# State-space convolution, then a gated feed-forward layer with indexed low-rank adapters

A Trainium2 kernel in raw Bass, and a series of changes to it. Each change is traced through the code, then its result is given.

The kernel first builds convolution taps for 32 channels and applies them to `xr` as Toeplitz matmuls over 16 channel pairs, copying the result into `x` where the length mask is set. Sixteen tiles of four batch rows then go through a gated layer and a down projection, each with low-rank adapters that `idx` selects per row. Most float32 operands of these layers are split into a `float32r` top part on ACT and a remainder on DVE or Pool, and PE sums products of these parts. Rows are reordered by DVE transposes and stores to `hrow` and `xrow`, which the sync queue loads back. The five engine queues each run `tiles`, with the first two tiles peeled as `k == 0` and `k == 1`, and counting semaphores order every buffer.

## The inputs

The reference program's inputs, by name, type and shape:

~~~text
x: float32 [64, 32, 512]
itok_B_8_3872: int32 [64]
itok_B_2_6: int32 [64]
L0_cond_log_dt: float32 [32]
L0_cond_C: float32 [32, 64, 2]
L0_cond_log_A_real: float32 [32, 64]
L0_cond_A_imag: float32 [32, 64]
L0_cond_D: float32 [32]
L1_cond_W_gate: float32 [1376, 512]
L1_cond_W_up: float32 [1376, 512]
L1_cond_W_down: float32 [512, 1376]
L1_cond_A_gate: float32 [1, 16, 16, 512]
L1_cond_B_gate: float32 [1, 16, 1376, 16]
L1_cond_A_up: float32 [1, 16, 16, 512]
L1_cond_B_up: float32 [1, 16, 1376, 16]
L1_cond_A_down: float32 [1, 16, 16, 1376]
L1_cond_B_down: float32 [1, 16, 512, 16]
~~~

## The kernel

This version passes the check below. Parts that the changes do not touch are left out, as marked.

~~~python
from contextlib import ExitStack
import concourse.bass as bass
from concourse import mybir
F32 = mybir.dt.float32
F32R = mybir.dt.float32r
I32 = mybir.dt.int32
ALU = mybir.AluOpType
ACT = mybir.ActivationFunctionType
P = 128
NB, NH, NL = 64, 32, 512
KB = NL // P
NM = 64
NF = 1376
FB = -(-NF // P)
Q = 32
FLAST = NF - (FB - 1) * P
R = 16
BT = 4
NT = NB // BT
LR = BT * R
CH = [(0, 512), (512, 512), (1024, NF - 1024)]
NC = len(CH)
BLK = [(0, 4), (4, 4), (8, 3)]
WG = 2 * NF
AW = KB * 2 * R
DW = FB * R
DA_W = 288
DB_W = NL - DA_W
RC = 4
PAIRS = NH // 2
PA, PB = 32, 16
HG = 8
NG = NH // HG
LOG2E, LN2_HI = 1.4426950408889634, 0.693359375
LN2_LO = 0.6931471805599453 - LN2_HI
PI = 3.141592653589793
PI_HI = 3.140625
PI_LO = PI - PI_HI
MAGIC = 12582912.0
ABS_BITS = 0x7FFFFFFF
SCALE = 0.5
N_PRM = 6
def chunk_col(c, up):
    return 2 * CH[c][0] + up * CH[c][1]
def program(nc, xT, xr, wgu, wd, atab, dtab, btab, bdtab, prm, lens, idx, out):
    top = ExitStack()
    with top:
        def sem(name):
            return top.enter_context(nc.semaphore(name))
        def sb(scope, name, shape, dt=F32):
            return scope.enter_context(nc.sbuf_tensor(name, shape, dt))
        xrow = nc.dram_tensor("xrow", (2 * P, NL), F32, kind="Internal")
        hrow = nc.dram_tensor("hrow", (FB * P, P), F32, kind="Internal")
        kpad = nc.dram_tensor("kpad", (NH, P + NL), F32, kind="Internal")
# ... lines 55 to 116 left out
        ps_g = [top.enter_context(nc.psum_tensor(f"ps_g{i}", [P, 512], F32)) for i in range(2)]
        ps_u = [top.enter_context(nc.psum_tensor(f"ps_u{i}", [P, 512], F32)) for i in range(2)]
        ps_da = top.enter_context(nc.psum_tensor("ps_da", [P, 512], F32))
        ps_db = top.enter_context(nc.psum_tensor("ps_db", [P, 512], F32))
        ps_x = [top.enter_context(nc.psum_tensor(f"ps_x{i}", [P, 512], F32)) for i in range(2)]
# ... lines 122 to 142 left out
        ag_ok = sem("ag_ok")
        b_in, d_in = sem("b_in"), sem("d_in")
        bd_in = sem("bd_in")
        b_hi, b_lo = sem("b_hi"), sem("b_lo")
        bd_hi, bd_lo = sem("bd_hi"), sem("bd_lo")
        ad_hi, ad_lo = sem("ad_hi"), sem("ad_lo")
        xt_ok, xhi_ok, xlo_ok = sem("xt_ok"), sem("xhi_ok"), sem("xlo_ok")
        a_ps, tm_ok, thi_ok, tlo_ok = sem("a_ps"), sem("tm_ok"), sem("thi_ok"), sem("tlo_ok")
        g_ps, u_ps, silu_ok, act_ok = sem("g_ps"), sem("u_ps"), sem("silu_ok"), sem("act_ok")
        hsq_ok, ht_ps, hthi_ok, htlo_ok = sem("hsq_ok"), sem("ht_ps"), sem("hthi_ok"), sem("htlo_ok")
        h_in = [sem(f"h_in{c}") for c in range(NC)]
        h_out = [sem(f"h_out{c}") for c in range(NC)]
        ad_ps = sem("ad_ps")
        xsq_ok, xrow_out, y_in, y_last = sem("xsq_ok"), sem("xrow_out"), sem("y_in"), sem("y_last")
        down_ps, td_ok, td_ps, tdhi_ok, tdlo_ok = (sem("down_ps"), sem("td_ok"), sem("td_ps"), sem("tdhi_ok"),
                                                   sem("tdlo_ok"))
        y_ps, y_ok, y_out = sem("y_ps"), sem("y_ok"), sem("y_out")
        def wait(eng, s, v):
            if not isinstance(v, int) or v > 0:
                eng.wait_ge(s, v)
        def tiles(eng, body):
            body(0, 0, 0, False)
            body(0, 1, 1, False)
            with eng.Fori(1, NT // 2 - 1) as a:
                body(a, 0, 2, False)
                body(a, 1, 2, False)
            body(NT // 2 - 1, 0, 2, False)
            body(NT // 2 - 1, 1, 2, True)
# ... lines 171 to 180 left out
        NP_GU = KB * NC
        NP_POOL = 2 * KB
        w_in = [sem(f"w_in{n}") for n in range(len(pieces))]
        w_top, w_rem_pool, w_rem_dve = sem("w_top"), sem("w_rem_pool"), sem("w_rem_dve")
        DT, NAR, DAR, DAI = 8, 9, 10, 11
        def taps_rows(g):
            return bass.AP(tensor=kpad, offset=g * HG * (P + NL) + P, ap=[[PB, PA], [P + NL, HG], [1, PB]])
        def shifted_taps(pair):
            return bass.AP(tensor=kpad, offset=pair * (2 * (P + NL)) + 1, ap=[[1, P], [P + NL, 2], [1, NL]])
        block = top.enter_context(nc.Block())
        @block.sync
        def _(sp):
            def load_piece(n):
                sp.dma_start(pieces[n][1], pieces[n][0]).then_inc(w_in[n], 16)
            def load_x(g, half):
                h0, nh = g * HG + half * (HG // 2), HG // 2
                w = KB * NB
                sp.dma_start(x[:, h0:h0 + nh, :, :].rearrange("p h k b -> p (h k b)"),
                             xT[:, h0 * w:(h0 + nh) * w]).then_inc(x_in[g], 16)
            def store_taps(g):
                sp.wait_ge(k_ready, g + 1)
                sp.dma_start(taps_rows(g), k_sb[:, g, :, :]).then_inc(k_out[g], 16)
            def load_toep(pair, slot, group):
                sp.wait_ge(k_out[group], 16)
                wait(sp, conv_ps, pair - RC + 1)
                sp.dma_start(toep[:, slot, :, :], shifted_taps(pair)).then_inc(toep_in[slot], 16)
            def load_um(pair, slot, first):
                if not first:
                    sp.wait_ge(conv_ps, pair - RC + 1)
                sp.dma_start(um[:, slot, :], xr[bass.ds(pair * P, P), :]).then_inc(um_in[slot], 16)
            def indices(a, q):
                return [sp.value_load(idx_sb[0:1, bass.ds((2 * a + q) * BT + b, 1)], min_val=0, max_val=15)
                        for b in range(BT)]
            def load_a(t, ids):
                wait(sp, ag_ok, t)
                for b in range(BT):
                    src = atab[bass.ds(ids[b], 1), :, :].rearrange("a p n -> (a p) n")
                    sp.dma_start(a_raw[:, b, :], src).then_inc(a_in, 16)
            def load_ad(t, ids):
                wait(sp, ad_lo, t)
                for b in range(BT):
                    src = dtab[bass.ds(ids[b], 1), :, :].rearrange("a p n -> (a p) n")
                    sp.dma_start(ad_raw[:, b, :], src).then_inc(d_in, 16)
            sp.dma_start(prm_sb[:, :, :], prm.rearrange("p (a h) -> p a h", a=N_PRM)).then_inc(prm_in, 16)
            sp.dma_start(len_i[:, :], lens.partition_broadcast(P)).then_inc(len_in, 16)
            sp.dma_start(idx_sb[0:1, :], idx.partition_broadcast(1)).then_inc(idx_in, 16)
            sp.wait_ge(consts, 1)
            sp.dma_start(kpad.ap()[:, 0:P], zeros[:, :]).then_inc(zero_out, 16)
            for pair in range(RC):
                load_um(pair, pair, True)
            load_x(0, 0)
            load_x(0, 1)
            for n in range(2 * KB):
                load_piece(n)
            sp.wait_ge(idx_in, 16)
            ids0 = indices(0, 0)
            sp.wait_ge(zero_out, 16)
            store_taps(0)
            load_piece(2 * KB)
            for pair in range(RC):
                load_toep(pair, pair, 0)
            for n in range(2 * KB + 1, NP_GU):
                load_piece(n)
            load_x(1, 0)
            store_taps(1)
            load_x(1, 1)
            load_x(2, 0)
            for pair in range(RC, 2 * RC):
                load_um(pair, pair - RC, False)
                load_toep(pair, pair - RC, 1)
                if pair == RC:
                    load_x(2, 1)
                if pair >= RC + 2:
                    store_taps(pair - RC)
                    load_x(3, pair - RC - 2)
            def load_b(t, ids):
                wait(sp, u_ps, NC * t)
                for up in range(2):
                    for b in range(BT):
                        src = btab[bass.ds(ids[b], 1), up * R:(up + 1) * R, :].rearrange("a r n -> (a r) n")
                        sp.dma_start(b_raw[up * LR + b * R:up * LR + (b + 1) * R, :], src).then_inc(b_in, 16)
            def load_bd(t, ids):
                wait(sp, bd_lo, t)
                for b in range(BT):
                    src = bdtab[bass.ds(ids[b], 1), :, :].rearrange("a r n -> (a r) n")
                    sp.dma_start(bd_raw[b * R:(b + 1) * R, :], src).then_inc(bd_in, 16)
            def store_x(t, slot):
                sp.wait_ge(xsq_ok, t + 1)
                for part in range(P // Q):
                    src = x_sq[part * Q:(part + 1) * Q, :].rearrange("q (k j p) -> q k j p", p=Q, k=KB)
                    into = bass.AP(tensor=xrow, offset=slot * P * NL + part * Q,
                                   ap=[[NL, Q], [P, KB], [Q * NL, P // Q], [1, Q]])
                    sp.dma_start(into, src).then_inc(xrow_out, 16)
            def load_y(t, slot, into):
                wait(sp, y_out, 16 * t)
                sp.dma_start(into, xrow.ap()[slot * P:(slot + 1) * P, :]).then_inc(y_in, 16)
            def store(t):
                sp.wait_ge(y_ok, 2 * t + 2)
                sp.dma_start(out[bass.ds(t * P, P), :], y_sb[:, :]).then_inc(y_out, 16)
            for pair in range(2 * RC, PAIRS):
                load_um(pair, pair % RC, False)
                load_toep(pair, pair % RC, pair // RC)
                if pair == 2 * RC:
                    load_a(0, ids0)
                if pair == 2 * RC + 1:
                    sp.wait_ge(mask_done, KB + 1)
                    load_b(0, ids0)
            for n in range(NP_GU, len(pieces)):
                load_piece(n)
            load_ad(0, ids0)
            load_bd(0, ids0)
            store_x(0, 0)
            def store_h(t, c):
                col, w = CH[c]
                sp.wait_ge(hsq_ok, NC * t + c + 1)
                for part in range(P // Q):
                    rows = x_sq if c == 1 else h_sq
                    src = rows[part * Q:(part + 1) * Q, 0:w].rearrange("q (f t) -> q f t", t=Q)
                    into = bass.AP(tensor=hrow, offset=col * P + part * Q, ap=[[P, Q], [Q * P, w // Q], [1, Q]])
                    sp.dma_start(into, src).then_inc(h_out[c], 16)
            def load_h(t, c):
                f0, nf = BLK[c]
                full = nf if c < NC - 1 else nf - 1
                sp.wait_ge(h_out[c], 16 * (P // Q) * (t + 1))
                src = bass.AP(tensor=hrow, offset=f0 * P * P, ap=[[P, P], [P * P, full], [1, P]])
                sp.dma_start(h_raw[c % 2][:, 0:full, :], src).then_inc(h_in[c], 16)
                if full < nf:
                    sp.dma_start(h_raw[c % 2][0:FLAST, full, :],
                                 hrow.ap()[(f0 + full) * P:(f0 + full) * P + FLAST, :]).then_inc(h_in[c], 16)
            y_end = h_raw[0][:, :, :].rearrange("p f n -> p (f n)")
            def body(a, q, k, last):
                t = 2 * a + q
                na, nq = (a, 1) if q == 0 else (a + 1, 0)
                if not last:
                    ids = indices(na, nq)
                    load_a(t + 1, ids)
                    store_h(t, 0)
                    store_h(t, 1)
                    load_h(t, 0)
                    store_h(t, 2)
                    load_b(t + 1, ids)
                    load_h(t, 1)
                    store_x(t + 1, nq)
                    load_ad(t + 1, ids)
                    load_h(t, 2)
                if last:
                    sp.wait_ge(htlo_ok, (NC + 1) * t)
                    sp.wait_ge(xrow_out, 16 * (P // Q) * NT)
                    sp.dma_start(y_end, xrow.ap()[q * P:(q + 1) * P, :]).then_inc(y_last, 16)
                if k > 0:
                    store(t - 1)
                if not last:
                    load_bd(t + 1, ids)
                    load_y(t, q, y_sb[:, :])
            tiles(sp, body)
            for half in range(2):
                c = slice(0, DA_W) if half == 0 else slice(DA_W, NL)
                sp.wait_ge(y_ok, 2 * (NT - 1) + half + 1)
                sp.dma_start(out[(NT - 1) * P:NT * P, c], y_end[:, c]).then_inc(y_out, 16)
            sp.wait_ge(y_out, 16 * (NT + 1))
        @block.gpsimd
        def _(pool):
            nc.gpsimd.memset(zeros[:, :], 0.0).then_inc(consts, 1)
            nc.gpsimd.iota(lvec[:, 0:PA], pattern=[[PB, PA]], base=0, channel_multiplier=0,
                           allow_small_or_imprecise_dtypes=True).then_inc(consts, 1)
            nc.gpsimd.iota(lvec[:, PA:PA + PB], pattern=[[1, PB]], base=0, channel_multiplier=0,
                           allow_small_or_imprecise_dtypes=True).then_inc(consts, 1)
            nc.gpsimd.iota(lcol[:, :], pattern=[[P, KB]], base=0, channel_multiplier=1,
                           allow_small_or_imprecise_dtypes=True).then_inc(consts, 1)
            nc.gpsimd.memset(half_pi[:, :], PI / 2).then_inc(consts, 1)
            nc.gpsimd.memset(ident[:, :], 0.0).then_inc(ident_s, 1)
            pool.wait_ge(ident_s, 1)
            nc.gpsimd.affine_select(out=ident[:, :], in_=ident[:, :], compare_op=ALU.not_equal, fill=1.0, base=0,
                                    pattern=[[-1, P]], channel_multiplier=1).then_inc(ident_s, 1)
            nc.gpsimd.memset(amask[:, :], SCALE).then_inc(amask_ok, 1)
            pool.wait_ge(amask_ok, 1)
            for h in range(2):
                v = amask[h * LR:(h + 1) * LR, :]
                nc.gpsimd.affine_select(out=v, in_=v, compare_op=ALU.is_ge, fill=0.0, base=0,
                                        pattern=[[-R, BT]], channel_multiplier=1).then_inc(amask_ok, 1)
            pool.wait_ge(amask_ok, 3)
            for h in range(2):
                v = amask[h * LR:(h + 1) * LR, :]
                nc.gpsimd.affine_select(out=v, in_=v, compare_op=ALU.is_ge, fill=0.0, base=R - 1,
                                        pattern=[[R, BT]], channel_multiplier=-1).then_inc(amask_ok, 1)
            def rem_part(n):
                pool.wait_ge(w_top, n + 1)
                nc.gpsimd.tensor_tensor(pieces[n][3], pieces[n][1], pieces[n][2].bitcast(F32),
                                        ALU.subtract).then_inc(w_rem_pool, 1)
            def pack_a(t):
                src = a_raw[:, :, :].rearrange("p b (k r) -> p k b r", r=R)
                nc.gpsimd.tensor_copy(a_gu[:, :, :, :], src).then_inc(ag_ok, 1)
            pool.wait_ge(k_ready, NG)
            for n in range(KB):
                rem_part(n)
            pool.wait_ge(a_in, 16 * BT)
            pack_a(0)
            for n in range(KB, NP_POOL):
                rem_part(n)
            def body(a, q, k, last):
                if not last:
                    t = 2 * a + q + 1
                    pool.wait_ge(xsq_ok, t)
                    pool.wait_ge(xlo_ok, t)
                    pool.wait_ge(a_ps, t)
                    pool.wait_ge(a_in, 16 * BT * (t + 1))
                    pool.wait_ge(x1_ok, PAIRS)
                    nc.gpsimd.tensor_copy(xt[:, :, :].rearrange("p k (h b) -> p k h b", b=BT),
                                          x[:, :, :, bass.ds(t * BT, BT)].rearrange("p h k b -> p k h b")
                                          ).then_inc(xt_ok, 1)
                    pack_a(t)
            tiles(pool, body)
        @block.scalar
        def _(act):
            def top_part(n):
                act.wait_ge(w_in[n], 16)
                nc.scalar.copy(pieces[n][2], pieces[n][1]).then_inc(w_top, 1)
            def magnitudes(g):
                for h in range(g * HG, (g + 1) * HG):
                    ins = nc.scalar.activation(gg[:, g, h - g * HG, :], lvec[:, :], ACT.Exp, scale=small[:, DAR, h:h + 1])
                ins.then_inc(mag_done, 1)
            def trig(g):
                s = g % 2
                act.wait_ge(trig_in, g + 1)
                if g >= 2:
                    act.wait_ge(k_ps, g - 1)
                nc.scalar.activation(e1[0:NM, s, :, :], ab[0:NM, s, :, :], ACT.Sin, bias=half_pi[0:NM, :],
                                     scale=-1.0).then_inc(trig_done, 1)
                nc.scalar.activation(e1[NM:P, s, :, :], rr[NM:P, s, :, :], ACT.Sin).then_inc(trig_done, 1)
                nc.scalar.activation(e2[0:NM, s, :, :], rr[0:NM, s, :, 0:PA], ACT.Sin).then_inc(trig_done, 1)
                nc.scalar.activation(e2[NM:P, s, :, :], ab[NM:P, s, :, 0:PA], ACT.Sin, bias=half_pi[NM:P, :],
                                     scale=-1.0).then_inc(trig_done, 1)
# ... lines 413 to 431 left out
            for n in range(4, NP_GU):
                top_part(n)
            def x_hi_part(t):
                act.wait_ge(xt_ok, t + 2)
                act.wait_ge(g_ps, NC * (t - 1) + 1)
                nc.scalar.copy(x_hi[:, :, :], xt[:, :, :]).then_inc(xhi_ok, 1)
            def b_hi_part(t):
                act.wait_ge(b_in, 16 * 2 * BT * (t + 1))
                wait(act, u_ps, NC * t)
                nc.scalar.copy(b_top[:, :], b_raw[:, :]).then_inc(b_hi, 1)
            act.wait_ge(k_ready, NG)
            b_hi_part(0)
            def ht_hi_part(t, c):
                f0, nf = BLK[c]
                raw, full = h_raw[c % 2], nf if c < NC - 1 else nf - 1
                act.wait_ge(h_in[c], 16 * (1 + nf - full) * (t + 1))
                wait(act, down_ps, NC * (t - 1) + c + 1)
                nc.scalar.copy(ht_hi[:, f0:f0 + full, :], raw[:, 0:full, :]).then_inc(hthi_ok, 1)
                if full < nf:
                    nc.scalar.copy(ht_hi[0:FLAST, f0 + full, :], raw[0:FLAST, full, :]).then_inc(hthi_ok, 1)
            def turned_hi_part(c):
                f0, nf = BLK[c]
                ps, full = ps_turn[c], nf if c < NC - 1 else nf - 1
                act.wait_ge(ht_ps, c + 1)
                nc.scalar.copy(ht_hi[:, f0:f0 + full, :],
                               ps[:, 0:full * P].rearrange("p (f t) -> p f t", t=P)).then_inc(hthi_ok, 1)
                if full < nf:
                    nc.scalar.copy(ht_hi[0:FLAST, f0 + full, :], ps[0:FLAST, full * P:nf * P]).then_inc(hthi_ok, 1)
            def ad_hi_part(t):
                act.wait_ge(d_in, 16 * BT * (t + 1))
                wait(act, down_ps, NC * t)
                nc.scalar.copy(wd_hi[:, :, NL:NL + LR].rearrange("p f (b r) -> p f b r", r=R),
                               ad_raw[:, :, :].rearrange("p b (f r) -> p f b r", r=R)).then_inc(ad_hi, 1)
            def bd_hi_part(t):
                act.wait_ge(bd_in, 16 * BT * (t + 1))
                wait(act, y_ps, t)
                nc.scalar.copy(bd_spl[0:LR, :], bd_raw[:, :]).then_inc(bd_hi, 1)
            def body(a, q, k, last):
                t = 2 * a + q
                def silu(c):
                    n = NC * t + c
                    act.wait_ge(g_ps, n + 1)
                    if last:
                        wait(act, ht_ps, c)
                    else:
                        wait(act, hsq_ok, n)
                    w = CH[c][1]
                    nc.scalar.activation(h_act[:, 0:w], ps_gate[c][:, 0:w], ACT.Silu).then_inc(silu_ok, 1)
                if k > 1:
                    td_hi_part(t - 2)
                if k > 0:
                    ht_hi_part(t - 1, 1)
                    b_hi_part(t)
                    bd_hi_part(t - 1)
                    ht_hi_part(t - 1, 2)
                else:
                    for n in range(NP_GU, NP_GU + 3):
                        top_part(n)
                act.wait_ge(tm_ok, t + 1)
                nc.scalar.copy(t_hi[:, :], t_m[:, :, :].rearrange("p h b -> p (h b)")).then_inc(thi_ok, 1)
                for c in range(NC):
                    silu(c)
                    if last:
                        turned_hi_part(c)
                if not last:
                    x_hi_part(t + 1)
                if k == 0:
                    for n in range(NP_GU + 3, NP_GU + 6):
                        top_part(n)
                if not last:
                    ht_hi_part(t, 0)
                ad_hi_part(t)
            def td_hi_part(t):
                act.wait_ge(td_ps, t + 1)
                wait(act, y_ps, t)
                nc.scalar.copy(td_hi[:, :], ps_x[0][:, 0:P]).then_inc(tdhi_ok, 1)
            act.wait_ge(xt_ok, 1)
# ... lines 509 to 516 left out
        def _(dve):
            count = [0]
            def chain(ins, now, beside=None, i=0):
                count[0] += 1
                ins.then_inc(steps, 1)
                if beside is not None:
                    beside(i)
                if now:
                    dve.wait_ge(steps, count[0])
            def step(ins, now=True):
                chain(ins, now)
            def sm(i, n=1):
                return small[:, i:i + n, :]
            V = nc.vector
            def exp_parts(src, at, n, beside=None):
                def step(ins, i):
                    chain(ins, True, beside, i)
# ... lines 534 to 544 left out
            def stt(o, i, i0, s, i1, op0, op1):
                step(V.scalar_tensor_tensor(out=sm(o), in0=sm(i0), scalar=s, in1=i1, op0=op0, op1=op1))
# ... lines 547 to 551 left out
            def mode_step(i):
                C0, C1, AI = prm_(3), prm_(4), prm_(2)
                ops = (lambda: V.tensor_tensor(sm(AI2), AI, AI, ALU.mult),
                       lambda: V.tensor_tensor(sm(C1AI), C1, AI, ALU.mult),
                       lambda: V.tensor_tensor(sm(C0AI), C0, AI, ALU.mult))
                if i < len(ops):
                    step(ops[i](), False)
# ... lines 559 to 582 left out
            def phase_step(g, i):
# ... lines 584 to 600 left out
                else:
                    ins = V.tensor_scalar(a_.bitcast(I32), r_.bitcast(I32), ABS_BITS, None, ALU.bitwise_and)
                ins.then_inc(phase_done if i < 5 else trig_in, 1)
            def phases(g, first=0):
                for i in range(first, 6):
                    phase_step(g, i)
            def length_mask_step(i):
                if i == 0:
                    dve.wait_ge(len_in, 16)
                    V.tensor_copy(len_f[:, :], len_i[:, :]).then_inc(mask_done, 1)
                elif i <= KB:
                    if i == 1:
                        dve.wait_ge(mask_done, 1)
                    V.tensor_scalar(lmask[:, i - 1, :], len_f[:, :], lcol[:, i - 1:i], None,
                                    ALU.is_gt).then_inc(mask_done, 1)
            beside = lambda i: phase_step(0, i)
            chain(V.tensor_scalar(sm(12), sm(DAI), 0.5, None, ALU.mult), True, beside, 0)
# ... lines 618 to 643 left out
            def taps(g):
                dve.wait_ge(k_ps, g + 1)
                step(V.tensor_copy(k_sb[:, g, :, :], ps_k[g % 2][0:PA, 0:HG * PB].rearrange("a (h b) -> a h b", b=PB)))
                V.scalar_tensor_tensor(out=k_sb[0:1, g, :, 0], in0=k_sb[0:1, g, :, 0], scalar=1.0,
                                       in1=prm_sb[0:1, 5, g * HG:(g + 1) * HG], op0=ALU.add,
                                       op1=ALU.add).then_inc(k_ready, 1)
# ... lines 650 to 665 left out
            def add_conv(pair):
                dve.wait_ge(conv_ps, pair + 1)
                dve.wait_ge(x_in[2 * pair // HG], 32)
                V.copy_predicated(x[:, 2 * pair:2 * pair + 2, :, :].rearrange("p h k b -> p h (k b)"),
                                  lmask[:, :, :].rearrange("p k b -> p (k b)").unsqueeze(1).broadcast_to([P, 2, KB * NB]),
                                  ps_c[pair % RC][:, :].rearrange("p (h n) -> p h n", h=2)).then_inc(x1_ok, 1)
            def select_conv(pair, b0, b1):
                dve.wait_ge(conv_ps, pair + 1)
                dve.wait_ge(x_in[2 * pair // HG], 32)
                return V.copy_predicated(
                    x[:, 2 * pair:2 * pair + 2, :, b0:b1],
                    lmask[:, :, b0:b1].unsqueeze(1).broadcast_to([P, 2, KB, b1 - b0]),
                    ps_c[pair % RC][:, :].rearrange("p (h k b) -> p h k b", h=2, k=KB)[:, :, :, b0:b1])
            def rem_part(n):
                dve.wait_ge(w_top, n + 1)
                V.tensor_tensor(pieces[n][3], pieces[n][1], pieces[n][2].bitcast(F32),
                                ALU.subtract).then_inc(w_rem_dve, 1)
            def take_x(h0, h1):
                return V.tensor_copy(xt[:, :, h0 * BT:h1 * BT].rearrange("p k (h b) -> p k h b", b=BT),
                                     x[:, h0:h1, :, 0:BT].rearrange("p h k b -> p k h b"))
# ... lines 686 to 695 left out
            dve.wait_ge(amask_ps, 1)
            V.tensor_copy(amask_t[:, :], ps_x[1][:, 0:LR]).then_inc(amaskt_ok, 1)
            dve.wait_ge(mask_done, KB + 1)
            add_conv(0)
            tables(2)
# ... lines 701 to 704 left out
            for pair in range(2, PAIRS - 2):
                add_conv(pair)
                if pair >= PAIRS - 6:
                    rem_part(NP_POOL + pair - (PAIRS - 6))
            def x_lo_part(t):
                dve.wait_ge(xhi_ok, t + 1)
                V.tensor_tensor(x_lo[:, :, :], xt[:, :, :], x_hi[:, :, :].bitcast(F32),
                                ALU.subtract).then_inc(xlo_ok, 1)
            def square_x(t):
                wait(dve, y_in, 16 * (t - 1))
                wait(dve, h_out[1], 16 * (P // Q) * t)
                V.transpose(x_sq[:, :], xt[:, :, :].rearrange("p k t -> p (k t)")).then_inc(xsq_ok, 1)
            def b_lo_part(t):
                dve.wait_ge(b_hi, t + 1)
                V.tensor_tensor(b_rem[:, :], b_raw[:, :], b_top[:, :].bitcast(F32), ALU.subtract).then_inc(b_lo, 1)
            def ad_lo_part(t):
                dve.wait_ge(ad_hi, t + 1)
                cols = lambda w: w[:, :, NL:NL + LR].rearrange("p f (b r) -> p f b r", r=R)
                V.tensor_tensor(cols(wd_lo), ad_raw[:, :, :].rearrange("p b (f r) -> p f b r", r=R),
                                cols(wd_hi).bitcast(F32), ALU.subtract).then_inc(ad_lo, 1)
            def bd_lo_part(t):
                dve.wait_ge(bd_hi, t + 1)
                V.tensor_tensor(bd_spl[LR:P, :], bd_raw[:, :], bd_spl[0:LR, :].bitcast(F32),
                                ALU.subtract).then_inc(bd_lo, 1)
            def td_lo_part(t):
                dve.wait_ge(tdhi_ok, t + 1)
                V.tensor_tensor(td_lo[:, :], ps_x[0][:, 0:P], td_hi[:, :].bitcast(F32), ALU.subtract).then_inc(tdlo_ok, 1)
            def finish(t, y, da, db):
                dve.wait_ge(y_ps, t + 1)
                if y is y_sb:
                    dve.wait_ge(y_in, 16 * t + 16)
                else:
                    dve.wait_ge(y_last, 16)
                V.tensor_tensor(y[:, 0:DA_W], y[:, 0:DA_W], da[:, 0:DA_W], ALU.add).then_inc(y_ok, 1)
                V.tensor_tensor(y[:, DA_W:NL], y[:, DA_W:NL], db[:, 0:DB_W], ALU.add).then_inc(y_ok, 1)
            def ht_lo_part(t, c, turned=False):
                f0, nf = BLK[c]
                full = nf if c < NC - 1 else nf - 1
                raw = ps_turn[c][:, :].rearrange("p (f t) -> p f t", t=P) if turned else h_raw[c % 2]
                dve.wait_ge(hthi_ok, (NC + 1) * t + c + 1 + (c == NC - 1))
                V.tensor_tensor(ht_lo[:, f0:f0 + full, :], raw[:, 0:full, :], ht_hi[:, f0:f0 + full, :].bitcast(F32),
                                ALU.subtract).then_inc(htlo_ok, 1)
                if full < nf:
                    V.tensor_tensor(ht_lo[0:FLAST, f0 + full, :], raw[0:FLAST, full, :],
                                    ht_hi[0:FLAST, f0 + full, :].bitcast(F32), ALU.subtract).then_inc(htlo_ok, 1)
            def td_m_part(t, db):
                dve.wait_ge(ad_ps, t + 1)
                wait(dve, td_ps, t)
                both = lambda v: v.unsqueeze(1).broadcast_to([P, 2, LR])
                V.tensor_tensor(td_m[:, :, :], both(db[:, DB_W:DB_W + LR]), both(amask_t[:, :]),
                                ALU.mult).then_inc(td_ok, 1)
            def body(a, q, k, last):
                t = 2 * a + q
                def gated(c):
                    n = NC * t + c
                    w = CH[c][1]
                    dve.wait_ge(silu_ok, n + 1)
                    dve.wait_ge(u_ps, n + 1)
                    V.tensor_tensor(h_act[:, 0:w], h_act[:, 0:w], ps_up[c][:, 0:w], ALU.mult).then_inc(act_ok, 1)
                def square_h(c):
                    n = NC * t + c
                    dve.wait_ge(act_ok, n + 1)
                    if c == 1:
                        dve.wait_ge(xrow_out, 16 * (P // Q) * (t + 1))
                    elif c == 0:
                        wait(dve, h_out[2], 16 * (P // Q) * t)
                    else:
                        dve.wait_ge(h_out[0], 16 * (P // Q) * (t + 1))
                    V.transpose((x_sq if c == 1 else h_sq)[:, 0:CH[c][1]], h_act[:, 0:CH[c][1]]).then_inc(hsq_ok, 1)
                if k > 1:
                    td_lo_part(t - 2)
                if k > 0:
                    ht_lo_part(t - 1, 1)
                    b_lo_part(t)
                if k > 1:
                    finish(t - 2, y_sb, ps_da, ps_db)
                if k > 0:
                    bd_lo_part(t - 1)
                    ht_lo_part(t - 1, 2)
                else:
                    for n in range(NP_GU, NP_GU + 3):
                        rem_part(n)
                dve.wait_ge(a_ps, t + 1)
                V.tensor_tensor(t_m[:, :, :], ps_x[1][:, 0:P].rearrange("p (h b) -> p h b", b=BT),
                                amask[:, :].unsqueeze(1).broadcast_to([P, NH, BT]), ALU.mult).then_inc(tm_ok, 1)
                dve.wait_ge(thi_ok, t + 1)
                V.tensor_tensor(t_lo[:, :], t_m[:, :, :].rearrange("p h b -> p (h b)"), t_hi[:, :].bitcast(F32),
                                ALU.subtract).then_inc(tlo_ok, 1)
                for c in range(NC):
                    gated(c)
                    if last:
                        ht_lo_part(t, c, True)
                    else:
                        square_h(c)
                if not last:
                    x_lo_part(t + 1)
                if k == 0:
                    for n in range(NP_GU + 3, NP_GU + 6):
                        rem_part(n)
                if not last:
                    square_x(t + 1)
                if k > 0:
                    td_m_part(t - 1, ps_db)
                if not last:
                    ht_lo_part(t, 0)
                ad_lo_part(t)
            b_lo_part(0)
            def first_x_lo(h0, h1):
                cols = slice(h0 * BT, h1 * BT)
                return V.tensor_tensor(x_lo[:, :, cols], xt[:, :, cols], x_hi[:, :, cols].bitcast(F32),
                                       ALU.subtract)
            dve.wait_ge(x1_ok, PAIRS - 2)
            take_x(0, NH - 4).then_inc(xt_ok, 1)
            add_conv(PAIRS - 2)
            dve.wait_ge(x0_hi, 1)
            first_x_lo(0, NH - 4).then_inc(x0_lo, 1)
            select_conv(PAIRS - 1, 0, BT).then_inc(x0_sel, 1)
            dve.wait_ge(x1_ok, PAIRS - 1)
            dve.wait_ge(x0_sel, 1)
            take_x(NH - 4, NH).then_inc(xt_ok, 1)
            select_conv(PAIRS - 1, BT, NB).then_inc(x1_ok, 1)
            dve.wait_ge(xhi_ok, 1)
            first_x_lo(NH - 4, NH).then_inc(xlo_ok, 1)
# ... lines 828 to 836 left out
        def _(pe):
            T = nc.tensor
            def taps(g):
                s = g % 2
                pe.wait_ge(tab_ready, 2 * g + 2)
                if g >= 2:
                    pe.wait_ge(k_ready, g - 1)
                for h in range(HG):
                    last = T.matmul(ps_k[s][0:PA, h * PB:(h + 1) * PB], e2[:, s, h, :], e1[:, s, h, PA:PA + PB],
                                    start=True, stop=True)
                last.then_inc(k_ps, 1)
            def conv(pair):
                slot = pair % RC
                pe.wait_ge(toep_in[slot], 16 * (pair // RC) + 16)
                pe.wait_ge(um_in[slot], 16 * (pair // RC) + 16)
                wait(pe, x1_ok, pair - RC + 1)
                for h in range(2):
                    at = h * KB * NB
                    for d in range(KB):
                        v = um[:, slot, h * KB * NB:h * KB * NB + (KB - d) * NB]
                        last = T.matmul(ps_c[slot][:, at + d * NB:at + KB * NB], toep[:, slot, h, d * P:(d + 1) * P],
                                        v, start=(d == 0), stop=(d == KB - 1))
                last.then_inc(conv_ps, 1)
            pe.wait_ge(amaskw_ok, 1)
            pe.wait_ge(ident_s, 2)
# ... lines 862 to 873 left out
            def lora_a(t):
                pe.wait_ge(ag_ok, t + 1)
                pe.wait_ge(xt_ok, t + 2)
                if isinstance(t, int) and t == 0:
                    pe.wait_ge(amaskt_ok, 1)
                else:
                    pe.wait_ge(act_ok, NC * t)
# ... lines 881 to 883 left out
                ins.then_inc(a_ps, 1)
            def down(f, bank, into):
                rows = P if f < FB - 1 else FLAST
                ps, c0, c1 = ((into[0], 0, DA_W), (into[1], DA_W, NL + LR))[bank]
                for hs, ws in ((ht_hi, wd_hi), (ht_hi, wd_lo), (ht_lo, wd_hi)):
                    ins = T.matmul(ps[:, 0:c1 - c0], hs[0:rows, f, :], ws[0:rows, f, c0:c1],
                                   start=(f == 0 and hs is ht_hi and ws is wd_hi),
                                   stop=(bank == 1 and f == FB - 1 and hs is ht_lo))
                return ins
            def down_chunk(t, c):
                pe.wait_ge(htlo_ok, (NC + 1) * t + c + 1 + (c == NC - 1))
                if c < NC - 1:
                    for f in range(BLK[c][0], BLK[c][0] + BLK[c][1]):
# ... lines 897 to 905 left out
            def transpose_td(t):
                pe.wait_ge(td_ok, t + 1)
                T.transpose(ps_x[0][:, 0:P], td_m[:, :, :].rearrange("p a r -> p (a r)"), ident[:, :]).then_inc(td_ps, 1)
            def down_lora(t, into):
                pe.wait_ge(tdlo_ok, t + 1)
                pe.wait_ge(bd_lo, t + 1)
                for ts, end in ((td_hi, False), (td_lo, True)):
                    T.matmul(into[0][:, 0:DA_W], ts[:, :], bd_spl[:, 0:DA_W], start=False, stop=end)
                    ins = T.matmul(into[1][:, 0:DB_W], ts[:, :], bd_spl[:, DA_W:NL], start=False, stop=end,
                                   skip_group_check=True)
                ins.then_inc(y_ps, 1)
            def lora_b(t, c):
                c0, w = CH[c]
                g, u = slice(0, LR), slice(LR, P)
                for ts, bs, end in ((t_hi, b_top, False), (t_hi, b_rem, False), (t_lo, b_top, True)):
                    gate = T.matmul(ps_gate[c][:, 0:w], ts[g, :], bs[g, c0:c0 + w], start=False, stop=end)
                    up = T.matmul(ps_up[c][:, 0:w], ts[u, :], bs[u, c0:c0 + w], start=False, stop=end)
                gate.then_inc(g_ps, 1)
                up.then_inc(u_ps, 1)
            def transpose_act(t, c):
                f0, nf = BLK[c]
                pe.wait_ge(act_ok, NC * t + c + 1)
                for f in range(nf):
                    rows = P if f0 + f < FB - 1 else FLAST
                    ins = T.transpose(ps_turn[c][0:rows, f * P:(f + 1) * P], h_act[:, f * P:f * P + rows], ident[:, :])
                ins.then_inc(ht_ps, 1)
            def body(a, q, k, last):
                t = 2 * a + q
                def base(c, up):
                    w = CH[c][1]
                    ps = (ps_up if up else ps_gate)[c]
                    col = chunk_col(c, up)
                    if k == 0 and not up:
                        pe.wait_ge(w_rem_pool if c < 2 else w_rem_dve, (KB, 2 * KB, KB)[c])
                    if c == 0 and not up:
                        if k == 0:
                            pe.wait_ge(x0_lo, 1)
                        pe.wait_ge(xlo_ok, t + 1)
                    if k > 0 and not up:
                        pe.wait_ge(act_ok, NC * (t - 1) + c + 1)
                    if c == 2 and up:
                        pe.wait_ge(tm_ok, t + 1)
                    for kb in range(KB):
                        for xs, ws in ((x_hi, w_hi), (x_hi, w_lo), (x_lo, w_hi)):
                            T.matmul(ps[:, 0:w], xs[:, kb, :], ws[:, kb, col:col + w],
                                     start=(kb == 0 and xs is x_hi and ws is w_hi), stop=False)
                base(0, 0)
                if k > 1:
                    transpose_td(t - 2)
                base(0, 1)
                base(1, 0)
                if k > 1:
                    down_lora(t - 2, (ps_da, ps_db))
                base(1, 1)
                lora_a(t)
                base(2, 0)
                base(2, 1)
                pe.wait_ge(tlo_ok, t + 1)
                pe.wait_ge(b_lo, t + 1)
                for c in range(NC):
                    lora_b(t, c)
                if k > 0:
                    pe.wait_ge(w_rem_dve, len(pieces) - NP_POOL)
                    pe.wait_ge(ad_lo, t)
                    if k > 1:
                        pe.wait_ge(y_ok, 2 * (t - 1))
                    for c in range(NC):
                        down_chunk(t - 1, c)
                        if last:
                            transpose_act(t, c)
# ... lines 976 to 997 left out
def kernel(x, itok_B_8_3872, itok_B_2_6, L0_cond_log_dt, L0_cond_C, L0_cond_log_A_real, L0_cond_A_imag, L0_cond_D,
# ... lines 999 to 1005 left out
    def interleave(g, u):
        return np.concatenate([m[..., s:s + w] for s, w in CH for m in (g, u)], axis=-1)
# ... lines 1008 to 1019 left out
    C = np.asarray(L0_cond_C)
# ... lines 1021 to 1030 left out
    ins = [nc.dram_tensor(k, v.shape, mybir.dt.from_np(v.dtype), kind="ExternalInput").ap() for k, v in arrays.items()]
    out = nc.dram_tensor("out", (NT * P, NL), F32, kind="ExternalOutput").ap()
# ... lines 1033 to 1037 left out
~~~

## The check

Each version is built for the chip and then run in the instruction-level simulator with its race detector on. The run must end, and the outputs must be finite and agree with the reference within bounds. A version can fail by a data race (a PSUM bank conflict among them), a semaphore race, a deadlock, NaN or inf, wrong values, a read of memory that it has not written, or a refusal by the build. The simulator fills memory that was never written with NaN and refuses most reads of bytes that still belong to an earlier tile.

## Change 1, to the kernel above

~~~diff
--- before.py
+++ after.py
@@ -149,11 +149,11 @@
         xt_ok, xhi_ok, xlo_ok = sem("xt_ok"), sem("xhi_ok"), sem("xlo_ok")
         a_ps, tm_ok, thi_ok, tlo_ok = sem("a_ps"), sem("tm_ok"), sem("thi_ok"), sem("tlo_ok")
         g_ps, u_ps, silu_ok, act_ok = sem("g_ps"), sem("u_ps"), sem("silu_ok"), sem("act_ok")
-        hsq_ok, ht_ps, hthi_ok, htlo_ok = sem("hsq_ok"), sem("ht_ps"), sem("hthi_ok"), sem("htlo_ok")
+        hsq_ok, h_out, ht_ps, hthi_ok, htlo_ok = (sem("hsq_ok"), sem("h_out"), sem("ht_ps"), sem("hthi_ok"),
+                                                  sem("htlo_ok"))
         h_in = [sem(f"h_in{c}") for c in range(NC)]
-        h_out = [sem(f"h_out{c}") for c in range(NC)]
         ad_ps = sem("ad_ps")
-        xsq_ok, xrow_out, y_in, y_last = sem("xsq_ok"), sem("xrow_out"), sem("y_in"), sem("y_last")
+        xsq_ok, xrow_out, y_in = sem("xsq_ok"), sem("xrow_out"), sem("y_in")
         down_ps, td_ok, td_ps, tdhi_ok, tdlo_ok = (sem("down_ps"), sem("td_ok"), sem("td_ps"), sem("tdhi_ok"),
                                                    sem("tdlo_ok"))
         y_ps, y_ok, y_out = sem("y_ps"), sem("y_ok"), sem("y_out")
@@ -297,17 +297,20 @@
                     rows = x_sq if c == 1 else h_sq
                     src = rows[part * Q:(part + 1) * Q, 0:w].rearrange("q (f t) -> q f t", t=Q)
                     into = bass.AP(tensor=hrow, offset=col * P + part * Q, ap=[[P, Q], [Q * P, w // Q], [1, Q]])
-                    sp.dma_start(into, src).then_inc(h_out[c], 16)
+                    sp.dma_start(into, src).then_inc(h_out, 16)
             def load_h(t, c):
                 f0, nf = BLK[c]
                 full = nf if c < NC - 1 else nf - 1
-                sp.wait_ge(h_out[c], 16 * (P // Q) * (t + 1))
+                if c == 2:
+                    sp.wait_ge(htlo_ok, (NC + 1) * t + 1)
+                else:
+                    sp.wait_ge(h_out, 16 * (P // Q) * (NC * t + (1, NC)[c]))
                 src = bass.AP(tensor=hrow, offset=f0 * P * P, ap=[[P, P], [P * P, full], [1, P]])
                 sp.dma_start(h_raw[c % 2][:, 0:full, :], src).then_inc(h_in[c], 16)
                 if full < nf:
                     sp.dma_start(h_raw[c % 2][0:FLAST, full, :],
                                  hrow.ap()[(f0 + full) * P:(f0 + full) * P + FLAST, :]).then_inc(h_in[c], 16)
-            y_end = h_raw[0][:, :, :].rearrange("p f n -> p (f n)")
+            body_y = h_raw[0][:, :, :].rearrange("p f n -> p (f n)")
             def body(a, q, k, last):
                 t = 2 * a + q
                 na, nq = (a, 1) if q == 0 else (a + 1, 0)
@@ -320,13 +323,12 @@
                     store_h(t, 2)
                     load_b(t + 1, ids)
                     load_h(t, 1)
+                    load_h(t, 2)
                     store_x(t + 1, nq)
                     load_ad(t + 1, ids)
-                    load_h(t, 2)
                 if last:
                     sp.wait_ge(htlo_ok, (NC + 1) * t)
-                    sp.wait_ge(xrow_out, 16 * (P // Q) * NT)
-                    sp.dma_start(y_end, xrow.ap()[q * P:(q + 1) * P, :]).then_inc(y_last, 16)
+                    load_y(0, q, body_y)
                 if k > 0:
                     store(t - 1)
                 if not last:
@@ -336,7 +338,7 @@
             for half in range(2):
                 c = slice(0, DA_W) if half == 0 else slice(DA_W, NL)
                 sp.wait_ge(y_ok, 2 * (NT - 1) + half + 1)
-                sp.dma_start(out[(NT - 1) * P:NT * P, c], y_end[:, c]).then_inc(y_out, 16)
+                sp.dma_start(out[(NT - 1) * P:NT * P, c], body_y[:, c]).then_inc(y_out, 16)
             sp.wait_ge(y_out, 16 * (NT + 1))
         @block.gpsimd
         def _(pool):
@@ -712,7 +714,7 @@
                                 ALU.subtract).then_inc(xlo_ok, 1)
             def square_x(t):
                 wait(dve, y_in, 16 * (t - 1))
-                wait(dve, h_out[1], 16 * (P // Q) * t)
+                wait(dve, h_out, 16 * (P // Q) * (NC * (t - 1) + 2))
                 V.transpose(x_sq[:, :], xt[:, :, :].rearrange("p k t -> p (k t)")).then_inc(xsq_ok, 1)
             def b_lo_part(t):
                 dve.wait_ge(b_hi, t + 1)
@@ -731,10 +733,7 @@
                 V.tensor_tensor(td_lo[:, :], ps_x[0][:, 0:P], td_hi[:, :].bitcast(F32), ALU.subtract).then_inc(tdlo_ok, 1)
             def finish(t, y, da, db):
                 dve.wait_ge(y_ps, t + 1)
-                if y is y_sb:
-                    dve.wait_ge(y_in, 16 * t + 16)
-                else:
-                    dve.wait_ge(y_last, 16)
+                dve.wait_ge(y_in, 16 * t + 16)
                 V.tensor_tensor(y[:, 0:DA_W], y[:, 0:DA_W], da[:, 0:DA_W], ALU.add).then_inc(y_ok, 1)
                 V.tensor_tensor(y[:, DA_W:NL], y[:, DA_W:NL], db[:, 0:DB_W], ALU.add).then_inc(y_ok, 1)
             def ht_lo_part(t, c, turned=False):
@@ -766,10 +765,8 @@
                     dve.wait_ge(act_ok, n + 1)
                     if c == 1:
                         dve.wait_ge(xrow_out, 16 * (P // Q) * (t + 1))
-                    elif c == 0:
-                        wait(dve, h_out[2], 16 * (P // Q) * t)
                     else:
-                        dve.wait_ge(h_out[0], 16 * (P // Q) * (t + 1))
+                        wait(dve, h_out, 16 * (P // Q) * (n - c // 2))
                     V.transpose((x_sq if c == 1 else h_sq)[:, 0:CH[c][1]], h_act[:, 0:CH[c][1]]).then_inc(hsq_ok, 1)
                 if k > 1:
                     td_lo_part(t - 2)
~~~

The change merges the three `h_out` semaphores into one, folds `y_last` into `y_in`, and moves `load_h(t, 2)` ahead of `store_x`. Two things are to be checked: whether the `h_out` count in `load_h(t, 0)` proves chunk 0's stores landed while chunk 1's are in flight, and whether `load_y(0, q, body_y)` reads `xrow` only after the last `store_x` has landed.

Each `store_h` issues `P // Q` = 4 DMAs of 16, so every chunk adds 64 to the single `h_out`. In tile 0 `store_h(0, 1)` follows `store_h(0, 0)` after a wait for `hsq_ok` 2 only, so both sets can be in flight. `load_h(0, 0)` then waits for 16 * 4 * 1 = 64. On DVE `square_h(2)` also waits for 16 * 4 * (2 - 1) = 64 before it overwrites `h_sq`, the source of chunk 0's stores.

The Trainium skill's DMA page says that a transfer's engines post their increments independently, and that a later transfer on the same semaphore can fill the count. Chunk 1's increments can therefore meet `h_out` 64 while chunk 0 is still moving: a semaphore race, harmful on a chip.

`load_y(0, q, body_y)` runs `wait(sp, y_out, 16 * t)` with t = 0, which emits no wait; the removed line awaited `xrow_out` 1024. `htlo_ok` 60 covers tile 14, whose `square_h(1)` awaited 960, so these two counts do not show `store_x(15, 1)` landed. Whether or not this read is a fault, it lies in the last tile, behind the first.

Verdict: it fails with a semaphore race.

Result: the version failed with a semaphore race.

~~~text
SemaphoreRace: DVE (I-2093) waits for semaphore $166 h_out >= 64, which can be met by SP (I-365) (incremented it to 16), SP (I-366) (incremented it to 32), SP (I-367) (incremented it to 48), SP (I-368) (incremented it to 64) and also by SP (I-370) (incremented it to 80), SP (I-371) (incremented it to 96), SP (I-372) (incremented it to 112), SP (I-373) (incremented it to 128): on hardware the wait may pass after either.
~~~

## Change 2, to the kernel above

~~~diff
--- before.py
+++ after.py
@@ -236,20 +236,16 @@
             ids0 = indices(0, 0)
             sp.wait_ge(zero_out, 16)
             store_taps(0)
-            load_piece(2 * KB)
             for pair in range(RC):
                 load_toep(pair, pair, 0)
-            for n in range(2 * KB + 1, NP_GU):
-                load_piece(n)
-            load_x(1, 0)
+                if pair < 2:
+                    load_x(1, pair)
+            load_x(2, 0)
             store_taps(1)
-            load_x(1, 1)
-            load_x(2, 0)
+            load_x(2, 1)
             for pair in range(RC, 2 * RC):
                 load_um(pair, pair - RC, False)
                 load_toep(pair, pair - RC, 1)
-                if pair == RC:
-                    load_x(2, 1)
                 if pair >= RC + 2:
                     store_taps(pair - RC)
                     load_x(3, pair - RC - 2)
@@ -280,11 +276,11 @@
             for pair in range(2 * RC, PAIRS):
                 load_um(pair, pair % RC, False)
                 load_toep(pair, pair % RC, pair // RC)
-                if pair == 2 * RC:
-                    load_a(0, ids0)
-                if pair == 2 * RC + 1:
-                    sp.wait_ge(mask_done, KB + 1)
-                    load_b(0, ids0)
+            for n in range(2 * KB, NP_GU):
+                load_piece(n)
+            load_a(0, ids0)
+            sp.wait_ge(mask_done, KB + 1)
+            load_b(0, ids0)
             for n in range(NP_GU, len(pieces)):
                 load_piece(n)
             load_ad(0, ids0)
~~~

The change reorders the sync queue's prologue, issuing `load_x` for groups 1 and 2 earlier and moving pieces `2 * KB` to `NP_GU - 1`, `load_a(0, ids0)` and `load_b(0, ids0)` behind the last `load_toep`. Two things are to be checked: whether the `conv_ps` waits ahead of those pieces are met without their `w_top` counts, and whether `pack_a(0)` and `b_hi_part(0)` block nothing the sync queue still awaits.

`load_um` and `load_toep` for pair 15 wait for `conv_ps` 12, that is `conv(11)`, which waits for `x1_ok` 8, given by `add_conv(0)` to `add_conv(7)`. The pair loop on DVE reaches its first `rem_part`, number 8 with `w_top` 9, at pair `PAIRS - 6` = 10. The `x` groups those pairs need are loaded ahead of the moved pieces. Apart from `load_x` itself, the printed lines touch a group of `x` only behind its `x_in` 32, so loading it earlier disturbs nothing there. ACT awaits `k_ready` `NG` right behind `for n in range(4, NP_GU):`, so the `trig` work for all taps stands ahead of the loop in which it now pauses at piece 8. The `conv_ps` waits need no `w_top` above 8.

Pool pauses at `pool.wait_ge(a_in, 16 * BT)` and ACT at `b_in` 128. From `store_taps(0)` up to `load_b(0, ids0)` the sync queue awaits `k_ready`, `k_out`, `conv_ps` and `mask_done` 5; DVE awaits that same 5 before `add_conv(0)`. `pack_a(0)` feeds `ag_ok`, used by `lora_a(0)` and `load_a(1)`; `b_hi_part(0)` feeds `b_lo_part(0)`, behind the pair loop. Neither precedes `conv(11)`, so no circle closes.

Verdict: it passes the check.

Result: the version passed the check.

## Change 3, to the kernel above

~~~diff
--- before.py
+++ after.py
@@ -383,11 +383,12 @@
                     pool.wait_ge(xsq_ok, t)
                     pool.wait_ge(xlo_ok, t)
                     pool.wait_ge(a_ps, t)
-                    pool.wait_ge(a_in, 16 * BT * (t + 1))
                     pool.wait_ge(x1_ok, PAIRS)
                     nc.gpsimd.tensor_copy(xt[:, :, :].rearrange("p k (h b) -> p k h b", b=BT),
                                           x[:, :, :, bass.ds(t * BT, BT)].rearrange("p h k b -> p k h b")
                                           ).then_inc(xt_ok, 1)
+                    pool.wait_ge(a_in, 16 * BT * (t + 1))
+                    pool.wait_ge(amaskt_ok, 1)
                     pack_a(t)
             tiles(pool, body)
         @block.scalar
~~~

On the gpsimd queue the change moves the `a_in` wait from before the `xt` copy to just before `pack_a(t)` and adds a wait for `amaskt_ok` there. Two things are to be checked: whether the `xt` copy needs no ordering that only the `a_in` wait gave it, and whether `amaskt_ok` reaches 1 without depending on anything in the gpsimd `body`.

`a_in` is raised by `load_a`, whose DMAs write `a_raw`; the `xt` copy reads `x` and writes `xt`. Four waits remain ahead of the copy. `xlo_ok` t closes `x_lo_part(t - 1)`, which itself waited for ACT's `xhi_ok` t. `xsq_ok` t closes `square_x(t - 1)`. `a_ps` t closes `lora_a(t - 1)`. `x1_ok` 16 closes DVE's writes of `x`, each of which waited for `x_in` 32. Both sides of the copy are ordered without `a_in`. That wait still precedes `pack_a(t)`, the reader of `a_raw`, with 4 * 16 per tile and the next load held by `ag_ok`; `a_ps` t also frees `a_gu`.

`amaskt_ok` is incremented by DVE's copy into `amask_t`, which stands ahead of `add_conv(0)` in DVE's order and follows `amask_ps` 1. Pool builds `ident` and `amask` ahead of `tiles(pool, body)`. On PE `lora_a(0)` carries `pe.wait_ge(amaskt_ok, 1)`, and Pool's body with t = 1 has already waited for `a_ps` 1, which that call raises. Whenever Pool reaches the new wait, `amaskt_ok` is 1, so it blocks nothing.

Verdict: it passes the check.

Result: the version passed the check.
